# A change to a kernel

A Trainium2 kernel in raw Bass for eight cores. Each change is traced through the code before it is run; then its result is given, and at the end why.

## The inputs

From the reference program:

~~~python
kernel_name = 'mk_seq_postln_d1_jaxref_1024_541b17'
~~~

The reference program's inputs, by name, type and shape, before any split over the cores:

~~~text
L0_attn_x: float32 [8, 2048, 1024]
L0_attn_ln1_g: float32 [1024]
L0_attn_ln1_b: float32 [1024]
L0_attn_Wk: float32 [1024, 1024]
L0_attn_Wv: float32 [1024, 1024]
L0_attn_Wr: float32 [1024, 1024]
L0_attn_Wo: float32 [1024, 1024]
L0_attn_time_decay: float32 [1024]
L0_attn_time_first: float32 [1024]
L0_attn_mix_k: float32 [1024]
L0_attn_mix_v: float32 [1024]
L0_attn_mix_r: float32 [1024]
L0_attn_ln2_g: float32 [1024]
L0_attn_ln2_b: float32 [1024]
L0_attn_Wfk: float32 [1024, 4096]
L0_attn_Wfv: float32 [4096, 1024]
L0_attn_Wfr: float32 [1024, 1024]
L0_ffn_W_experts: float32 [8, 1024, 1024]
L0_ffn_b_experts: float32 [8, 1024]
L0_ffn_W_router: float32 [8, 1024]
L0_ffn_b_router: float32 [8]
~~~

## The kernel

This version passes the check below. Parts that the changes do not touch are left out, as marked.

~~~python
import numpy as np
import concourse.bass as bass
import concourse.mybir as mybir
from concourse.bass_utils import run_bass_kernel_spmd
F32 = mybir.dt.float32
BF16 = mybir.dt.bfloat16
I32 = mybir.dt.int32
U32 = mybir.dt.uint32
ALU = mybir.AluOpType
ACT = mybir.ActivationFunctionType
AX = mybir.AxisListType
D = 1024
NT = 8
L = 2048
C = 512
NC = L // C
NG = L // 128
F = 4096
E = 8
LNEPS = 1e-5
WKVEPS = 1e-8
ACT_SET_LN_EXP = 6
PAD = 60000.0
NR = 9
REG = 2048
HT = 22
NTILE = 2 * HT
XGR = 6
XTR = 3
RGR = 6
YOR = 4
NW = 5 * NC
def build_nc():
    nc = bass.Bass("TRN2", target_bir_lowering=False)
    def din(name, shape):
        return nc.dram_tensor(name, shape, F32, kind="ExternalInput").ap()
    def dint(name, shape, dt):
        return nc.dram_tensor(name, shape, dt, kind="Internal").ap()
# ... lines 39 to 50 left out
    brouter_h = din("b_router", [1, E])
    out_h = nc.dram_tensor("out", [L, D], F32, kind="ExternalOutput").ap()
# ... lines 53 to 62 left out
    MB = 17536
    CAP = 211808
    A0 = 12288
    cur = [0]
    def size_of(shape, dtype):
        return int(np.prod(shape[1:])) * (2 if dtype == BF16 else 4)
    def const_at(name, shape, dtype):
        off = cur[0]
        cur[0] = (off + size_of(shape, dtype) + 31) & ~31
        assert cur[0] <= A0, (name, cur[0])
        return nc.alloc_sbuf_tensor_at(name, shape, dtype, offset=MB + off)
    def at(name, shape, dtype, off):
        assert A0 + off + size_of(shape, dtype) <= CAP, (name, off)
        return nc.alloc_sbuf_tensor_at(name, shape, dtype, offset=MB + A0 + off)
# ... lines 77 to 82 left out
    iota_f = const_at("iota_f", [128, 128], F32)
    iota_p = const_at("iota_p", [128, 1], F32)
    ident_f = const_at("ident_f", [128, 128], F32)
    ident_b = const_at("ident_b", [128, 128], BF16)
    tri_b = const_at("tri_b", [128, 128], BF16)
    ones_b = const_at("ones_b", [128, 128], BF16)
    ones_f = const_at("ones_f", [1, 128], F32)
    wrt_sb = const_at("wrt_sb", [128, NT * E], F32)
    br_sb = const_at("br_sb", [1, E], F32)
    bexp_sb = const_at("bexp_sb", [E, D], BF16)
    carA = const_at("carA", [128, NT], F32)
    carB = const_at("carB", [128, NT], F32)
    st = [const_at(f"st{i}", [128, 12], F32) for i in range(2)]
    mv = [const_at(f"mv{i}", [128, 2], F32) for i in range(2)]
    ngm = [const_at(f"ngm{i}", [128, 1], F32) for i in range(2)]
# ... lines 98 to 102 left out
    lg = const_at("lg", [128, 8], F32)
# ... lines 104 to 115 left out
    t16 = const_at("t16", [128, 16], F32)
    rwsel = const_at("rwsel", [128, 2], F32)
    rank = const_at("rank", [128, 2], F32)
    ridx = const_at("ridx", [128, 2], F32)
    ridxu = [[const_at(f"ridxu{i}_{r}", [128, 1], U32) for r in range(2)] for i in range(2)]
    rowt = [[const_at(f"rowt{i}_{r}", [128, 4], F32) for r in range(2)] for i in range(2)]
    rwT_b = const_at("rwT_b", [E, 128], BF16)
    cnt = const_at("cnt", [128, 16], F32)
    cnti = const_at("cnti", [128, 16], I32)
    ntl = const_at("ntl", [128, 16], F32)
    inc_ = const_at("inc_", [128, 16], F32)
    ge16 = const_at("ge16", [128, 16], F32)
    gn16 = const_at("gn16", [128, 16], F32)
# ... lines 129 to 152 left out
    XP = C + 2
# ... lines 154 to 175 left out
    x3b = [at(f"x3b{i}", [128, D], BF16, 190496 + 2048 * i) for i in range(2)]
    x3T = at("x3T", [128, D], F32, 194592)
    Wxp = [at(f"Wxp{k}", [128, E * D], BF16, 16384 * k) for k in range(NT)]
    KORD = [4, 5, 6, 0, 1, 2, 3, 7]
    xg = [at(f"xg{i}", [128, D], BF16, 131104 + 2048 * i) for i in range(XGR)]
    xgT = [at(f"xgT{i}", [128, D], BF16, 143392 + 2048 * i) for i in range(XTR)]
    yo = [at(f"yo{i}", [128, D], F32, o) for i, o in enumerate((149536, 153632, 157728, 180256))]
    rg = [at(f"rg{i}", [128, D], F32, o) for i, o in enumerate((163872, 167968, 172064, 176160, 190496, 194592))]
    tabs = [at(f"tabs{r}", [HT, 512], F32, 180256 + 2048 * r) for r in range(2)]
    tabd = [at(f"tabd{r}", [HT, 3 * 128], F32, 184352 + 2048 * r) for r in range(2)]
    bank = [nc.alloc_psum_tensor(f"bank{i}", [128, 512], F32) for i in range(8)]
    Tb = [bank[i].bitcast(BF16) for i in range(2)]
    Tf = [bank[0], bank[1]]
    KB, VB, RB, WB = bank[2], bank[3], bank[4], [bank[6], bank[7]]
    KKB, RRB, FB = [bank[2], bank[3]], [bank[4], bank[5]], [bank[6], bank[7]]
    YB = [[bank[2 + 2 * i], bank[3 + 2 * i]] for i in range(3)]
    def sem(name):
        return nc.alloc_semaphore(name)
    col_ld, wrt_ld, br_ld, bexp_ld = sem("col_ld"), sem("wrt_ld"), sem("br_ld"), sem("bexp_ld")
    const, cdve, ewc, padset = sem("const"), sem("cdve"), sem("ewc"), sem("padset")
# ... lines 196 to 225 left out
    lgm, negs, exs = sem("lgm"), sem("negs"), sem("exs")
    rwds, rwtm, rwts, biasm, biase = (
        sem("rwds"), sem("rwtm"), sem("rwts"), sem("biasm"), sem("biase"))
# ... lines 229 to 238 left out
    def rows_of(h, g):
        return h[g * 128:(g + 1) * 128, :]
    def xtile(g):
        return xr[g - 2] if g in (2, 3) else xl[g % 2]
    def xtile_ld(g):
        return (xl_ld[g], 16) if g < 4 else (xl_ld[g % 2], 16 * (g // 2))
    def xnc(d, o, w):
        return xn[:, d * XP + o: d * XP + o + w]
    def ync(d, o, w):
        return yn[:, d * XP + o: d * XP + o + w]
    def blk(t, d):
        return t[:, d * C:(d + 1) * C]
    def wq(t, kt, o, w):
        return t[:, kt * D + o: kt * D + o + w]
    def halves(t, h):
        return t[:, h * C:(h + 1) * C]
    def u_ff(c, d):
        return 32 + d if c == 0 else 24 + 16 * c + d
    def u_rt(g, h):
        c, i = g // 4, g % 4
        return (48 + 16 * c if c < NC - 1 else 40 + 16 * c) + 2 * i + h
    def stages(c, idx):
        return [(s, 4 * c + i) for i in range(4) for s in (idx - 2 * i - 2,) if 0 <= s <= 4]
    def attn_t(c, d):
        lo = 2 if c == 0 else 0
        if c + 1 < NC and lo <= d < lo + 4:
            return [(c + 1, 2 * (d - lo)), (c + 1, 2 * (d - lo) + 1)]
        return []
    def attn_mix(c, d):
        if c + 1 == NC:
            return []
        if c == 0:
            return [[], [], [0], [1, 2], [3, 4], [5], [6], [7]][d]
        return [[0], [1], [2], [3], [4], [5], [6, 7], []][d]
# ... lines 273 to 276 left out
    def sq_src(h, off, w, n):
        return bass.AP(h.tensor, off, [[w, 128], [128 * w, NT], [1, n]])
    def sq_dst(t, o, n):
        return bass.AP(t, o, [[NT * D, 128], [D, NT], [1, n]])
    def load_xl(e, g):
        if g > 5:
            e.wait_ge(zs, g - 1)
        elif g > 3:
            e.wait_ge(zs, g - 3)
        e.dma_start(xtile(g)[:], rows_of(x_h, g)).then_inc(xtile_ld(g)[0], 16)
    def load_xr(e, g):
        if g > 1:
            e.wait_ge(wev, 2 * (g - 1))
        else:
            e.wait_ge(zs, 3 + g)
        e.dma_start(xr[g % 2][:], rows_of(x_h, g)).then_inc(xr_ld[g % 2], 16)
    def store_x2(e, g):
        e.wait_ge(wev, 2 * (g + 1))
        e.dma_start(rows_of(x2_hbm, g), xw[g % 2][:]).then_inc(x2_st[g % 2], 16)
    def store_z2(e, g):
        e.wait_ge(z2s, g + 1)
        e.dma_start(rows_of(z2_hbm, g), z2[g % 2][:]).then_inc(z2_st[g % 2], 16)
    def sync_prog(e):
        for g in range(4):
            load_xl(e, g)
        e.dma_start(cols[:], cols_h).then_inc(col_ld, 16)
        e.dma_start(wrt_sb[:], wrt_h).then_inc(wrt_ld, 16)
        e.dma_start(br_sb[:], brouter_h).then_inc(br_ld, 16)
        for g in range(4, 6):
            load_xl(e, g)
        e.wait_ge(padset, 2)
        for r in range(2):
            e.dma_start(bass.AP(tab_hbm[r].tensor, 0, [[NR * REG * 4 // 128, 128], [1, NR * REG * 4 // 128]]),
                        padt[:]).then_inc(tab_init[r], 16)
        for c in range(NC + 1):
            for d in range(NT):
# ... lines 313 to 322 left out
                if c == 4 and d == 0:
# ... lines 324 to 327 left out
                    e.dma_start(bass.AP(z2in, 0, [[4 * D, 128], [D, 4], [1, D]]),
                                bass.AP(z2_hbm.tensor, 0, [[D, 128], [128 * D, 4], [1, D]])).then_inc(z2in_ld, 16)
                    e.wait_ge(wfk_ca[1], 16)
                    e.dma_start(sq_dst(wring[1], 0, D), sq_src(wfk_b, D, F, D)).then_inc(ring_ld[1], 16)
# ... lines 332 to 362 left out
    def load_s(e, g):
        if g > 3:
            e.wait_ge(x3p_st[g % 4], 16 * (g // 4))
        e.wait_ge(x2_st[g % 2], 16 * (g // 2 + 1))
        e.dma_start(x3[g % 4][:], rows_of(x2_hbm, g)).then_inc(s_ld[g % 4], 16)
    def load_xh(e, g):
        for h in range(2):
            n = 2 * g + h
            if n > 1:
                e.wait_ge(xas, n - 1)
            e.dma_start(xh[h][:], x_h[g * 128:(g + 1) * 128, h * C:(h + 1) * C]).then_inc(xh_ld[h], 16)
    def store_x3b(e, g):
        e.wait_ge(x3c, g + 1)
        e.dma_start(rows_of(x3b_hbm, g), x3b[g % 2][:]).then_inc(x3b_st[g % 2], 16)
    def store_x3p(e, g):
        e.wait_ge(biase, 2 * (g + 1))
        e.dma_start(rows_of(x3p_hbm, g), x3[g % 4][:]).then_inc(x3p_st[g % 4], 16)
    def load_z2in(e, c):
        e.wait_ge(tp, u_ff(c - 1, 7) + 1)
        for i in range(2):
            e.wait_ge(z2_st[i], 16 * 2 * (c + 1))
        e.dma_start(bass.AP(z2in, 0, [[4 * D, 128], [D, 4], [1, D]]),
                    bass.AP(z2_hbm.tensor, c * C * D, [[D, 128], [128 * D, 4], [1, D]])).then_inc(z2in_ld, 16)
    def ff_sync(e):
        e.wait_ge(womm, 32)
# ... lines 388 to 392 left out
        for c in range(NC):
# ... lines 394 to 404 left out
            else:
                e.wait_ge(rrmm, 32)
                e.wait_ge(exp_ca, 16 * E)
                for k in (4, 5, 6):
                    load_plane(e, k, 0, E)
                load_plane(e, 7, 0, E // 2)
            for i in range(4):
                store_x3b(e, 4 * c + i)
                if i == 3:
                    store_x3p(e, 4 * c)
    def load_plane(e, k, lo, hi):
        e.dma_start(bass.AP(Wxp[k], lo * D, [[E * D, 128], [D, hi - lo], [1, D]]),
                    bass.AP(wexp_b.tensor, lo * D * D + k * 128 * D, [[D, 128], [D * D, hi - lo], [1, D]])
                    ).then_inc(wx_ld[k], 16)
    def moe_sync(e):
        e.wait_ge(ffe, 32)
        for k in range(3):
            load_plane(e, k, 0, E)
        for i in range(1, 4):
            store_x3p(e, 12 + i)
        load_plane(e, 3, 0, E)
        load_plane(e, 7, E // 2, E)
        for t in range(HT):
            e.wait_ge(yev, 2 * (t + 1))
            e.dma_start(y_hbm[t * 128:(t + 1) * 128, :], yo[t % YOR][:]).then_inc(y_st[t % YOR], 16)
        for i in range(YOR):
            e.wait_ge(o_st[i], 16 * sum(1 for t in range(HT, NTILE) if t % YOR == i))
    def pe_attn_t(e, c, d):
        n = 8 * c + d
        if d == 0:
            e.wait_ge(zs, 4 * (c + 1))
        if n > 1:
            e.wait_ge(te, n - 1)
        for i in range(4):
            m = e.transpose(Tb[n % 2][:, i * 128:(i + 1) * 128], z[i][:, d * 128:(d + 1) * 128], ident_b[:])
        m.then_inc(tp, 1)
    def pe_ff_t(e, c, d):
        n = u_ff(c, d)
        if d == 0:
            e.wait_ge(z2in_ld, 16 * (c + 1))
        e.wait_ge(te, n - 1)
        for i in range(4):
            m = e.transpose(Tb[n % 2][:, i * 128:(i + 1) * 128], z2in[:, i * D + d * 128: i * D + d * 128 + 128],
                            ident_b[:])
        m.then_inc(tp, 1)
    def pe_group(e, out, lhs, rhs, n, s, ready=None):
        for kt in range(n):
            if ready is not None:
                e.wait_ge(ready, kt + 1)
            m = e.matmul(out, lhs(kt), rhs(kt), start=(kt == 0), stop=(kt == n - 1))
        m.then_inc(s, 1)
    def pe_wo(e, c, d):
        n = 8 * c + d
        i, h = d // 2, d % 2
        if d == 0:
            e.wait_ge(ws, 8 * (c + 1))
            if c == 0:
                e.wait_ge(wo_ld, 16)
        if n > 1:
            e.wait_ge(wev, n - 1)
        pe_group(e, WB[h][:], lambda kt: wr_[c % 2][:, kt * C + i * 128: kt * C + i * 128 + 128],
                 lambda kt: wq(Wo_sb, kt, h * C, C), NT, womm)
# ... lines 467 to 500 left out
    def pe_stage(e, s, g):
        c = g // 4
        if s == 0:
            e.wait_ge(x3n, g + 1)
            for h in range(2):
                u = u_rt(g, h)
                e.wait_ge(te, u - 1)
                for j in range(4):
                    m = e.transpose(Tf[u % 2][:, j * 128:(j + 1) * 128],
                                    x3[g % 4][:, (4 * h + j) * 128:(4 * h + j + 1) * 128], ident_f[:])
                m.then_inc(tp, 1)
        elif s == 1:
            e.wait_ge(te, u_rt(g, 1) + 1)
            e.wait_ge(rre, 8 * (c + 1))
            if g == 0:
                e.wait_ge(wrt_ld, 16)
                e.wait_ge(br_ld, 16)
            else:
                e.wait_ge(rwts, g)
            for kt in range(NT):
                e.matmul(RRB[1][:, 0:8], x3T[:, kt * 128:(kt + 1) * 128], wrt_sb[:, kt * E:(kt + 1) * E],
                         start=(kt == 0), stop=False)
            e.matmul(RRB[1][:, 0:8], ones_f[0:1, :], br_sb[0:1, :], start=False, stop=True).then_inc(lgm, 1)
        elif s == 2:
            e.wait_ge(rwds, g + 1)
            e.matmul(RRB[1][:, 16:32], tri_b[:], oh[g % 2][:], start=True, stop=False)
            e.matmul(RRB[1][:, 16:32], ones_b[:], cum[:], start=False, stop=True)
            e.transpose(RRB[1][0:8, 128:256], rwd[:], ident_f[:]).then_inc(rwtm, 1)
        else:
            h = s - 3
            e.wait_ge(rwts, g + 1)
            e.wait_ge(rre, 8 * (c + 1))
            if g == 0 and h == 0:
                e.wait_ge(bexp_ld, 16)
            if 2 * g + h:
                e.wait_ge(biase, 2 * g + h)
            e.matmul(RRB[0][:, 0:C], rwT_b[0:E, :], bexp_sb[0:E, h * C:(h + 1) * C],
                     start=True, stop=True).then_inc(biasm, 1)
    def pe_ff(e):
        for c in range(NC):
            for j in range(32):
                q = j // 8
                n = 32 * c + j
                if j == 0:
                    e.wait_ge(yms, 8 * (c + 1))
                if j % 8 == 0:
                    w = 5 * c + q
                    e.wait_ge(ring_ld[w % 2], 16 * (w // 2 + 1))
                if n > 1:
                    e.wait_ge(relu, n - 1)
                elif n == 0:
                    e.wait_ge(eks, 32)
                else:
                    e.wait_ge(pvs, 32)
                slot = wring[(5 * c + q) % 2]
                pe_group(e, KKB[n % 2][:], lambda kt: wq(slot, kt, (j % 8) * 128, 128), lambda kt: blk(ym, kt), NT, kkmm)
                if c and j % 4 == 3:
                    for s, g in stages(c - 1, 8 + j // 4):
                        pe_stage(e, s, g)
            w = 5 * c + 4
            e.wait_ge(ring_ld[w % 2], 16 * (w // 2 + 1))
            if c == 0:
                e.wait_ge(qes, 32)
            else:
                e.wait_ge(biase, 8 * c)
                e.wait_ge(rwts, 4 * c)
            for k in range(8):
                n = 8 * c + k
                i, h = k // 2, k % 2
                if n > 1:
                    e.wait_ge(rre, n - 1)
                pe_group(e, RRB[h][:], lambda kt: ync(kt, 1 + i * 128, 128), lambda kt: wq(wring[w % 2], kt, h * C, C),
                         NT, rrmm)
            for k in range(8):
                n = 8 * c + k
                i, h = k // 2, k % 2
                if k == 0:
                    e.wait_ge(sq, 32 * (c + 1))
                    if c == 0:
                        for q in range(4):
                            e.wait_ge(wfv_ld[q], 16)
                        e.wait_ge(wev, 32)
                if n > 1:
                    e.wait_ge(ffe, n - 1)
                pe_group(e, FB[h][:], lambda j: kk[j][:, i * 128:(i + 1) * 128],
                         lambda j: wq(Wfv_q[j // 8], j % 8, h * C, C), 32, ffmm)
                if k == 0 and c + 1 < NC:
                    for d in range(NT):
                        pe_ff_t(e, c + 1, d)
                for s, g in stages(c, k):
                    pe_stage(e, s, g)
        for idx in range(8, 13):
            for s, g in stages(NC - 1, idx):
                pe_stage(e, s, g)
    def pe_index(e):
        e.wait_ge(rows, NG)
        e.matmul(RRB[1][:, 32:48], ones_b[:], cum[:], start=True, stop=True).then_inc(cntm, 1)
        e.wait_ge(blks, 1)
        for r in range(2):
            m = e.transpose(RRB[1][0:1, 256 + 128 * r: 384 + 128 * r], eoff[:, r:r + 1], ident_f[:])
        m.then_inc(eofm, 1)
        e.wait_ge(tabc, 1)
        e.wait_ge(ffe, 32)
        for r in range(2):
            for w in range(3):
                m = e.transpose(FB[0][:, (3 * r + w) * HT:(3 * r + w + 1) * HT], tabd[r][:, w * 128:(w + 1) * 128],
                                ident_f[0:HT, 0:HT])
        m.then_inc(tabm, 1)
    def pe_xt(e, t):
        e.wait_ge(xg_ld[t % XGR], 16 * (t // XGR + 1))
        if t > 1:
            e.wait_ge(xte, t - 1)
        for kt in range(NT):
            m = e.transpose(Tb[t % 2][:, kt * 128:(kt + 1) * 128], xg[t % XGR][:, kt * 128:(kt + 1) * 128], ident_b[:])
        m.then_inc(xtp, 1)
    def pe_moe(e):
        e.wait_ge(idxs, 2)
        e.wait_ge(eoffs, 1)
        e.wait_ge(relu, 32 * NC)
        e.wait_ge(te, u_rt(NG - 1, 1) + 1)
        pe_xt(e, 0)
        for t in range(NTILE):
# ... lines 623 to 628 left out
            with e.register() as slot_reg:
# ... lines 630 to 632 left out
                for i, kt in enumerate(KORD):
                    if t == 0:
                        e.wait_ge(wx_ld[kt], 32 if kt == 7 else 16)
                    for h in range(2):
                        m = e.matmul(YB[t % 3][h][:], xgT[t % XTR][:, kt * 128:(kt + 1) * 128],
# ... lines 638 to 645 left out
    def pe_prog(e):
        e.wait_ge(cdve, 1)
        pe_attention(e)
        e.wait_ge(cdve, 3)
        e.wait_ge(const, NCONST)
        pe_ff(e)
        pe_index(e)
        pe_moe(e)
    def act_ln_small(e, mvt, rst, ngt):
        e.activation(rst[:, 0:1], mvt[:, 1:2], ACT.Ln, bias=lneps[:, 0:1])
        e.drain()
        e.activation(rst[:, 0:1], rst[:, 0:1], ACT.Exp, scale=-0.5)
        e.drain()
        e.activation(rst[:, 1:2], ngt[:, 0:1], ACT.Identity, scale=rst[:, 0:1])
        e.drain()
    def act_z(e, g):
        e.wait_ge(bn1, g + 1)
        act_ln_small(e, mv[g % 2], rs[g % 2], ngm[g % 2])
        if g % 4 == 0 and g:
            e.wait_ge(tp, 8 * (g // 4))
        e.activation(z[g % 4][:], xtile(g)[:], ACT.Identity, scale=rs[g % 2][:, 0:1],
                     bias=rs[g % 2][:, 1:2]).then_inc(zs, 1)
    def act_evac(e, c, d):
        n = 8 * c + d
        e.wait_ge(tp, n + 1)
        if c:
            e.wait_ge(mix, 8 * (c - 1) + d + 1)
            e.copy(xnc(d, 0, 1), xnc(d, C, 1))
            e.drain()
        e.activation(xnc(d, 1, C), Tb[n % 2][:, 0:C], ACT.Identity, scale=g1[:, d:d + 1],
                     bias=b1[:, d:d + 1]).then_inc(te, 1)
    def act_ff_evac(e, c, d):
        n = u_ff(c, d)
        e.wait_ge(tp, n + 1)
        if c:
            if d == 0:
                e.wait_ge(yms, 8 * c)
                e.wait_ge(rrmm, 8 * c)
            e.copy(ync(d, 0, 1), ync(d, C, 1))
            e.drain()
        elif d == 0:
            e.wait_ge(ynz, 1)
        e.activation(ync(d, 1, C), Tb[n % 2][:, 0:C], ACT.Identity, scale=g2[:, d:d + 1],
                     bias=b2[:, d:d + 1]).then_inc(te, 1)
    def act_z2(e, g):
        e.wait_ge(bn2, g + 1)
        act_ln_small(e, mv2[g % 2], rs2[g % 2], ngm2[g % 2])
        if g > 1:
            e.wait_ge(z2_st[g % 2], 16 * (g // 2))
        e.activation(z2[g % 2][:], xw[g % 2][:], ACT.Identity, scale=rs2[g % 2][:, 0:1],
                     bias=rs2[g % 2][:, 1:2]).then_inc(z2s, 1)
    def act_ek(e, n):
        e.wait_ge(kmm, n + 1)
        if n > 1:
            e.wait_ge(scb, n - 1)
        e.activation(ek[n % 2][:], KB[:], ACT.Exp).then_inc(eks, 1)
    def act_lnb(e, n):
        e.wait_ge(scb, n + 1)
        e.copy(carB[:, n % NT: n % NT + 1], Bs[n % 2][:, C - 1:C]).then_inc(carb, 1)
        e.drain()
        e.activation(Bs[n % 2][:], Bs[n % 2][:], ACT.Ln, bias=wkveps[:, 0:1]).then_inc(lnb, 1)
    def act_q(e, n):
        e.wait_ge(rmm, n + 1)
        if n > 1:
            e.wait_ge(ws, n - 1)
        e.activation(qs[n % 2][:], RB[:], ACT.Exp, scale=-1.0).then_inc(qes, 1)
        e.drain()
        e.activation(qs[n % 2][:], qs[n % 2][:], ACT.Ln, bias=1.0).then_inc(l1s, 1)
    def act_rc(e, n):
        e.wait_ge(lsum, n + 1)
        e.activation(qs[n % 2][:], qs[n % 2][:], ACT.Exp, scale=-1.0).then_inc(rcs, 1)
# ... lines 717 to 742 left out
    def act_stage(e, s, g):
        if s == 0:
            if g:
                e.wait_ge(lgm, g)
            for h in range(2):
                u = u_rt(g, h)
                e.wait_ge(tp, u + 1)
                e.copy(x3T[:, h * C:(h + 1) * C], Tf[u % 2][:]).then_inc(te, 1)
        elif s == 1:
            e.wait_ge(negs, g + 1)
            e.activation(ex8[:], mx8[:], ACT.Exp, bias=negm[:, 0:1]).then_inc(exs, 1)
    def act_ln3(e, g):
        e.wait_ge(bn3, g + 1)
        act_ln_small(e, mv2[g % 2], rs2[g % 2], ngm2[g % 2])
        e.activation(x3[g % 4][:], x3[g % 4][:], ACT.Identity, scale=rs2[g % 2][:, 0:1],
                     bias=rs2[g % 2][:, 1:2]).then_inc(x3n, 1)
    def act_ff(e):
        for c in range(NC):
# ... lines 761 to 769 left out
            for s in range(8 + 2):
                e.drain()
                if s < 8:
# ... lines 773 to 775 left out
                    e.wait_ge(rrmm, n + 1)
                    e.activation(rrt[s % 3][:], RRB[s % 2][:], ACT.Exp, scale=-1.0).then_inc(rre, 1)
                if 1 <= s < 9:
                    e.activation(rrt[(s - 1) % 3][:], rrt[(s - 1) % 3][:], ACT.Ln, bias=1.0)
                if s >= 2:
                    k = s - 2
                    e.activation(halves(rr[k // 2], k % 2), rrt[k % 3][:], ACT.Exp, scale=-1.0).then_inc(rrs, 1)
            for k in range(8):
                if k == 0 and c + 1 < NC:
                    for d in range(NT):
                        act_ff_evac(e, c + 1, d)
                if k % 2 == 1:
                    act_ln3(e, 4 * c + k // 2)
                for s, g in stages(c, k):
                    act_stage(e, s, g)
        for idx in range(8, 13):
            for s, g in stages(NC - 1, idx):
                act_stage(e, s, g)
    def act_moe(e):
        def evac(t):
            e.wait_ge(xtp, t + 1)
            if t >= XTR:
                e.wait_ge(pmm, t - XTR + 1)
            e.copy(xgT[t % XTR][:], Tb[t % 2][:]).then_inc(xte, 1)
        evac(0)
        for t in range(NTILE):
            if t + 1 < NTILE:
                evac(t + 1)
            if t > HT:
                act_fin(e, t - 1)
        act_fin(e, NTILE - 1)
    def act_fin(e, t):
        k = t - HT
        e.wait_ge(bn4, k + 1)
        act_ln_small(e, mv[k % 2], rs[k % 2], ngm[k % 2])
        e.activation(yo[t % YOR][:], yo[t % YOR][:], ACT.Identity, scale=rs[k % 2][:, 0:1],
                     bias=rs[k % 2][:, 1:2]).then_inc(lno, 1)
    def act_prog(e):
        e.add_instruction(mybir.InstLoadActFuncSet(
            name=e.bass.get_next_instruction_name(), act_func_set_id=ACT_SET_LN_EXP, ins=[], outs=[]))
        e.wait_ge(const, 3)
        for g in range(4):
            act_z(e, g)
        e.wait_ge(const, NCONST)
        e.wait_ge(col_ld, 16)
        e.activation(tdtmp[:], td, ACT.Exp)
# ... lines 822 to 827 left out
    def dve_stats(e, src, stt, mvt, ngt, s):
        e.bn_stats(stt[:, 0:6], src[:, 0:C])
        e.bn_stats(stt[:, 6:12], src[:, C:D])
        e.drain()
        e.bn_aggr(mvt[:], stt[:])
        e.drain()
        e.tensor_scalar(ngt[:], mvt[:, 0:1], -1.0, None, ALU.mult).then_inc(s, 1)
    def dve_ln1(e, g):
        s, v = xtile_ld(g)
        e.wait_ge(s, v)
        if g > 1:
            e.wait_ge(zs, g - 1)
        dve_stats(e, xtile(g), st[g % 2], mv[g % 2], ngm[g % 2], bn1)
    def mix_one(e, dst, m, c, d, s):
        e.scalar_tensor_tensor(blk(dst[c % 2], d), blk(xm_r[c % 2], d), m[:, d:d + 1], xnc(d, 0, C),
                               ALU.mult, ALU.add).then_inc(s, 1)
    def dve_dx(e, c, d):
        e.wait_ge(te, 8 * c + d + 1)
        if c > 1 and d == 0:
            e.wait_ge(rmm, 8 * (c - 1))
        e.tensor_tensor(blk(xm_r[c % 2], d), xnc(d, 1, C), xnc(d, 0, C), ALU.subtract)
        e.drain()
    def dve_mix(e, c, d):
        dve_dx(e, c, d)
        mix_one(e, xm_k, mk, c, d, mixk)
        mix_one(e, xm_v, mvv, c, d, mixv)
        mix_one(e, xm_r, mr, c, d, mix)
    def dve_scan(e, n):
# ... lines 856 to 868 left out
        else:
            ia, ib = carA[:, d:d + 1], carB[:, d:d + 1]
            e.wait_ge(carb, 8 * (c - 1) + d + 1)
        e.tensor_tensor_scan(Bs[n % 2][:], ew_b, ek[n % 2][:], ib, ALU.mult, ALU.add).then_inc(scb, 1)
        e.tensor_tensor_scan(As[n % 2][:], ew_b, pp[n % 2][:], ia, ALU.mult, ALU.add)
    def dve_lsum(e, n):
        e.wait_ge(lnb, n + 1)
        e.wait_ge(l1s, n + 1)
        e.tensor_tensor(qs[n % 2][:], qs[n % 2][:], Bs[n % 2][:], ALU.add).then_inc(lsum, 1)
    def dve_w(e, n):
        c, d = n // NT, n % NT
        e.wait_ge(rcs, n + 1)
        if c > 1 and d == 0:
            e.wait_ge(womm, 8 * (c - 1))
        if n == 0:
            for r in range(2):
                e.wait_ge(tab_init[r], 16)
        e.tensor_copy(carA[:, d:d + 1], As[n % 2][:, C - 1:C])
        e.tensor_tensor(blk(wr_[c % 2], d), As[n % 2][:], qs[n % 2][:], ALU.mult).then_inc(ws, 1)
    def dve_resid(e, c, d):
# ... lines 889 to 891 left out
        if h == 0:
            e.wait_ge(xr_ld[g % 2], 16 * (g // 2 + 1))
            if g > 1:
                e.wait_ge(z2s, g - 1)
                e.wait_ge(x2_st[g % 2], 16 * (g // 2))
        e.tensor_tensor(halves(xw[g % 2], h), WB[h][:], halves(xr[g % 2], h), ALU.add).then_inc(wev, 1)
        e.drain()
        e.bn_stats(st2[g % 2][:, 6 * h:6 * h + 6], halves(xw[g % 2], h))
# ... lines 900 to 904 left out
    def dve_ym(e, c, d):
        n = u_ff(c, d)
        e.wait_ge(te, n + 1)
        if c and d == 0:
            e.wait_ge(kkmm, 32 * c)
        e.tensor_tensor(blk(ym, d), ync(d, 1, C), ync(d, 0, C), ALU.add).then_inc(yms, 1)
    def dve_attention(e):
        for d in range(NT):
# ... lines 913 to 934 left out
        for d in range(NT):
            dve_resid(e, NC - 1, d)
            dve_ym(e, 0, d)
    def dve_stage(e, s, g):
        if s == 1:
            e.wait_ge(lgm, g + 1)
            e.tensor_copy(lg[:], RRB[1][:, 0:8])
            e.drain()
            e.max(mx8[:], lg[:])
            e.drain()
            e.tensor_scalar(negm[:], mx8[:, 0:1], -1.0, None, ALU.mult).then_inc(negs, 1)
            e.max_index(ix8[:], mx8[:], lg[:])
            e.drain()
            e.tensor_copy(ixf[:], ix8[:, 0:2])
# ... lines 949 to 965 left out
            e.drain()
            e.scalar_tensor_tensor(rwd[:], o12[:, 0:8], pw[:, 0:1], rwd[:], ALU.mult, ALU.add).then_inc(rwds, 1)
        elif s == 2:
            e.wait_ge(rwtm, g + 1)
# ... lines 970 to 984 left out
                e.tensor_scalar(rowt[g % 2][r][:, 0:1], iota_p[:], float(g * 128), None, ALU.add)
                e.tensor_copy(rowt[g % 2][r][:, 2:3], ridx[:, 0:1])
            e.drain()
            for r in range(2):
                i = e.tensor_copy(rowt[g % 2][r][:, 1:2], rwsel[:, r:r + 1])
            i.then_inc(rows, 1)
            if g:
                e.wait_ge(biasm, 2 * g)
            e.tensor_copy(rwT_b[:], RRB[1][0:8, 128:256]).then_inc(rwts, 1)
        elif s >= 3:
            h = s - 3
            e.wait_ge(biasm, 2 * g + h + 1)
            e.wait_ge(x3c, g + 1)
            e.tensor_tensor(halves(x3[g % 4], h), RRB[0][:, 0:C], halves(x3[g % 4], h), ALU.add).then_inc(biase, 1)
    def dve_ff(e):
        for c in range(NC):
            for j in range(32):
                e.wait_ge(relu, 32 * c + j + 1)
                e.tensor_tensor(kk[j][:], kk[j][:], kk[j][:], ALU.mult).then_inc(sq, 1)
                if c and j % 4 == 3:
                    for s, g in stages(c - 1, 8 + j // 4):
                        dve_stage(e, s, g)
            for k in range(8):
                n = 8 * c + k
                g, h = 4 * c + k // 2, k % 2
                if k == 0:
                    e.wait_ge(rrs, 8 * (c + 1))
                e.wait_ge(ffmm, n + 1)
                if n > 1:
                    e.wait_ge(x3a, n - 1)
                e.tensor_tensor(t1[n % 2][:], FB[h][:], halves(rr[k // 2], h), ALU.mult).then_inc(ffe, 1)
                e.wait_ge(x3a, n + 1)
                e.bn_stats(st2[g % 2][:, 6 * h:6 * h + 6], halves(x3[g % 4], h))
                if h == 1:
                    if g > 1:
                        e.wait_ge(x3n, g - 1)
                    e.drain()
                    e.bn_aggr(mv2[g % 2][:], st2[g % 2][:])
                    e.drain()
                    e.tensor_scalar(ngm2[g % 2][:], mv2[g % 2][:, 0:1], -1.0, None, ALU.mult).then_inc(bn3, 1)
                if c + 1 < NC and k in (1, 2):
                    for d in range(4 * (k - 1), 4 * k):
                        dve_ym(e, c + 1, d)
                for s, g in stages(c, k):
                    dve_stage(e, s, g)
        for idx in range(8, 13):
            for s, g in stages(NC - 1, idx):
                dve_stage(e, s, g)
    def dve_index(e):
        def role(t, r):
            return t[:, 8 * r:8 * r + 8]
        e.wait_ge(cntm, 1)
        e.tensor_scalar(cnt[:], RRB[1][:, 32:48], 127.0, None, ALU.add)
        e.drain()
        e.tensor_copy(cnti[:], cnt[:])
        e.drain()
        e.tensor_single_scalar(cnti[:], cnti[:], 7, ALU.arith_shift_right)
        e.drain()
        e.tensor_copy(ntl[:], cnti[:])
        e.drain()
        for r in range(2):
            e.tensor_tensor_scan(role(inc_, r), ones8[:], role(ntl, r), 0.0, ALU.mult, ALU.add)
        e.drain()
        e.tensor_scalar(ge16[:], inc_[:], iota_p[:, 0:1], None, ALU.is_le)
        e.drain()
        e.tensor_tensor(gn16[:], ge16[:], ntl[:], ALU.mult)
        e.tensor_reduce(et[:], bass.AP(ge16, 0, [[16, 128], [8, 2], [1, 8]]), AX.X, ALU.add)
        e.drain()
        e.tensor_reduce(it[:], bass.AP(gn16, 0, [[16, 128], [8, 2], [1, 8]]), AX.X, ALU.add)
        e.tensor_scalar(eoff[:], et[:], 7.0, None, ALU.min)
        e.drain()
        e.tensor_scalar(it[:], it[:], iota_p[:, 0:1], -1.0, ALU.subtract, ALU.mult)
        e.drain()
        e.tensor_scalar(it[:], it[:], 15.0, None, ALU.min)
        e.drain()
        e.scalar_tensor_tensor(blk_f[:], et[:], 16.0, it[:], ALU.mult, ALU.add)
        e.tensor_scalar(eoff[:], eoff[:], float(D), None, ALU.mult)
        e.drain()
        for r in range(2):
            i = e.tensor_copy(blk_u[r][:], blk_f[:, r:r + 1])
        i.then_inc(blks, 1)
        e.tensor_scalar(dlt[:], ntl[:, 0:8], 128.0, -float(REG), ALU.mult, ALU.add)
        e.wait_ge(eofm, 1)
        e.tensor_copy(eoff_i[:], RRB[1][0:1, 256:512]).then_inc(eoffs, 1)
        for r in range(2):
            e.wait_ge(tab_ld, 32)
            i = e.tensor_copy(bass.AP(tabd[r], 0, [[384, HT], [128, 3], [1, 128]]),
                              bass.AP(tabs[r], 0, [[512, HT], [1, 3], [4, 128]]))
        i.then_inc(tabc, 1)
        e.wait_ge(tabm, 1)
        for r in range(2):
            e.tensor_copy(tok_u[r][:], FB[0][:, 66 * r: 66 * r + HT])
            i = e.tensor_copy(rwc[r][:], FB[0][:, 66 * r + HT: 66 * r + 2 * HT])
        i.then_inc(idxs, 1)
        e.tensor_copy(code[:], FB[0][:, 66 + 2 * HT: 66 + 3 * HT])
        e.drain()
        e.tensor_copy(yid[:], code[:])
        for x in range(1, E):
            e.drain()
            e.tensor_scalar(ytmp[:], code[:], float(REG * x), dlt[:, x - 1:x], ALU.is_ge, ALU.mult)
            e.drain()
            e.tensor_tensor(yid[:], yid[:], ytmp[:], ALU.add)
        e.drain()
        e.tensor_copy(yid_u[:], yid[:]).then_inc(idxs, 1)
    def dve_moe(e):
        for t in range(NTILE):
            r, k = (0, t) if t < HT else (1, t - HT)
            for h in range(2):
                if h == 0:
                    e.wait_ge(pmm, t + 1)
                    e.wait_ge(rg_ld[t % RGR], 16 * (t // RGR + 1))
                    if t >= YOR:
                        p = t - YOR
                        if p < HT:
                            e.wait_ge(y_st[t % YOR], 16 * (p // YOR + 1))
                        else:
                            e.wait_ge(o_st[t % YOR], 16 * sum(1 for q in range(HT, p + 1) if q % YOR == t % YOR))
                e.scalar_tensor_tensor(halves(yo[t % YOR], h), YB[t % 3][h][:], rwc[r][:, k:k + 1],
                                       halves(rg[t % RGR], h), ALU.mult, ALU.add).then_inc(yev, 1)
            if r:
                if k > 1:
                    e.wait_ge(lno, k - 1)
                e.drain()
                dve_stats(e, yo[t % YOR], st[k % 2], mv[k % 2], ngm[k % 2], bn4)
    def dve_prog(e):
        e.wait_ge(const, 2)
        e.tensor_scalar(ident_b[:], iota_f[:], iota_p[:, 0:1], None, ALU.is_equal).then_inc(cdve, 1)
        for g in range(4):
            dve_ln1(e, g)
        e.tensor_scalar(ident_f[:], iota_f[:], iota_p[:, 0:1], None, ALU.is_equal).then_inc(cdve, 1)
        e.tensor_scalar(tri_b[:], iota_f[:], iota_p[:, 0:1], None, ALU.is_gt).then_inc(cdve, 1)
        e.wait_ge(const, NCONST)
        e.wait_ge(col_ld, 16)
        dve_attention(e)
        dve_ff(e)
        dve_index(e)
        dve_moe(e)
    NCONST = 13
    def cast_load(e, dst, src, s):
        e.dma_start(dst, src).then_inc(s, 16)
    def pool_casts(e, k):
        if k < 4:
            cast_load(e, bass.AP(wfk_b.tensor, k * D, [[F, D], [1, D]]), bass.AP(Wfk_h.tensor, k * D, [[F, D], [1, D]]),
                      wfk_ca[k])
        elif k == 4:
            cast_load(e, wfr_b, Wfr_h, wfr_ca)
        elif k < 9:
            q = k - 5
            cast_load(e, wfv_b[q * D:(q + 1) * D, :], Wfv_h[q * D:(q + 1) * D, :], wfv_ca[q])
        else:
            ex = k - 9
            cast_load(e, wexp_b[ex], WexpT_h[ex], exp_ca)
    def pool_attention(e):
        for k in range(9):
            e.wait_ge(kmm, 3 * k + 4)
            pool_casts(e, k)
        e.wait_ge(tp, 32)
        e.wait_ge(zs, 16)
        e.wait_ge(mix, 32)
        e.memset(bass.AP(yn, 0, [[NT * XP, 128], [XP, NT], [1, 1]]), 0.0).then_inc(ynz, 1)
    def pool_xadd(e, g):
        e.wait_ge(s_ld[g % 4], 16 * (g // 4 + 1))
        for h in range(2):
            e.wait_ge(xh_ld[h], 16 * (g + 1))
            e.tensor_tensor(halves(x3[g % 4], h), xh[h][:], halves(x3[g % 4], h), ALU.add).then_inc(xas, 1)
    def pool_stage(e, s, g):
        if s == 2:
            e.wait_ge(rows, g + 1)
            for r in range(2):
                e.indirect_dma_start(tab_hbm[r], bass.IndirectOffsetOnAxis(ridxu[g % 2][r][:], 0),
                                     rowt[g % 2][r][:], None).then_inc(sc_st[g % 2][r], 16)
    def pool_ff(e):
        for c in range(NC):
            if c:
                for m in range(5):
                    for s, g in stages(c - 1, 8 + m):
                        pool_stage(e, s, g)
            for i in range(4):
                pool_xadd(e, 4 * c + i)
            if c == 0:
                e.wait_ge(kkmm, 24)
            for k in ((9, 10), (11, 12, 13), (14, 15, 16), ())[c]:
                pool_casts(e, k)
            for k in range(8):
                n = 8 * c + k
                g, h = 4 * c + k // 2, k % 2
                e.wait_ge(ffe, n + 1)
                e.tensor_tensor(halves(x3[g % 4], h), t1[n % 2][:], halves(x3[g % 4], h), ALU.add).then_inc(x3a, 1)
                if h == 1:
                    e.wait_ge(x3n, g + 1)
                    if g > 1:
                        e.wait_ge(x3b_st[g % 2], 16 * (g // 2))
                    e.tensor_copy(x3b[g % 2][:], x3[g % 4][:]).then_inc(x3c, 1)
                for s, g in stages(c, k):
                    pool_stage(e, s, g)
        for idx in range(8, 13):
            for s, g in stages(NC - 1, idx):
                pool_stage(e, s, g)
    def pool_moe(e):
        last_row = e.to_reg(L - 1)
        last_y = e.to_reg(HT * 128 - 1)
        e.wait_ge(blks, 1)
        for i in range(2):
            for r in range(2):
                e.wait_ge(sc_st[i][r], 16 * 8)
        for i in range(2):
            e.wait_ge(x3b_st[i], 16 * 8)
        for r in range(2):
            src = bass.AP(tab_hbm[r].tensor, 0, [[512, NR * 16], [1, 512]])
            e.indirect_dma_start(tabs[r][:], None, src, bass.IndirectOffsetOnAxis(blk_u[r][0:HT, :], 0)
                                 ).then_inc(tab_ld, 16)
        e.wait_ge(idxs, 1)
        def gather_x(t):
            r, k = (0, t) if t < HT else (1, t - HT)
            if t >= XGR:
                e.wait_ge(xtp, t - XGR + 1)
            e.indirect_dma_start(xg[t % XGR][:], None, x3b_hbm, bass.IndirectOffsetOnAxis(tok_u[r][:, k:k + 1], 0),
                                 bounds_check=last_row, oob_is_err=False).then_inc(xg_ld[t % XGR], 16)
        def gather_r(t):
            r, k = (0, t) if t < HT else (1, t - HT)
            if t >= RGR:
                e.wait_ge(yev, 2 * (t - RGR + 1))
            if t == 0:
                for i in range(4):
                    e.wait_ge(x3p_st[i], 16 * 4)
            if t == HT:
                e.wait_ge(idxs, 2)
                for i in range(YOR):
                    e.wait_ge(y_st[i], 16 * sum(1 for q in range(HT) if q % YOR == i))
            if r == 0:
                e.indirect_dma_start(rg[t % RGR][:], None, x3p_hbm, bass.IndirectOffsetOnAxis(tok_u[0][:, k:k + 1], 0),
                                     bounds_check=last_row, oob_is_err=False).then_inc(rg_ld[t % RGR], 16)
            else:
                e.indirect_dma_start(rg[t % RGR][:], None, y_hbm, bass.IndirectOffsetOnAxis(yid_u[:, k:k + 1], 0),
                                     bounds_check=last_y, oob_is_err=False).then_inc(rg_ld[t % RGR], 16)
        def scatter(t):
            k = t - HT
            e.wait_ge(lno, k + 1)
            e.indirect_dma_start(out_h, bass.IndirectOffsetOnAxis(tok_u[1][:, k:k + 1], 0), yo[t % YOR][:], None,
                                 bounds_check=last_row, oob_is_err=False).then_inc(o_st[t % YOR], 16)
        for t in range(5):
            gather_x(t)
            if t > 1:
                gather_r(t - 2)
        for t in range(NTILE):
            if t + 3 == HT:
                for k in range(t + 5, t + 9):
                    gather_x(k)
            elif t + 5 < NTILE and not HT - 3 < t <= HT:
                gather_x(t + 5)
            if t + 3 < NTILE:
                gather_r(t + 3)
            if t - 3 >= HT:
                scatter(t - 3)
        for t in range(NTILE - 3, NTILE):
            scatter(t)
    def pool_prog(e):
        e.iota(iota_f[:], [[1, 128]], channel_multiplier=0, allow_small_or_imprecise_dtypes=True).then_inc(const, 1)
        e.iota(iota_p[:], [[1, 1]], channel_multiplier=1, allow_small_or_imprecise_dtypes=True).then_inc(const, 1)
        e.memset(lneps[:], LNEPS).then_inc(const, 1)
        for h in range(2):
            for dst, src, s in [(Wk_sb, Wk_h, wk_ld), (Wv_sb, Wv_h, wv_ld), (Wr_sb, Wr_h, wr_ld)]:
                cast_load(e, sq_dst(dst, h * C, C), sq_src(src, h * C, D, C), s[h])
        cast_load(e, sq_dst(Wo_sb, 0, D), sq_src(Wo_h, 0, D, D), wo_ld)
        cast_load(e, bexp_sb[:], bexp_h, bexp_ld)
        e.memset(wkveps[:], WKVEPS).then_inc(const, 1)
        e.memset(ones_b[:], 1.0).then_inc(const, 1)
        e.memset(ones_f[:], 1.0).then_inc(const, 1)
        e.memset(ones8[:], 1.0).then_inc(const, 1)
        e.memset(cum[:], 0.0).then_inc(const, 1)
        e.memset(bass.AP(xn, 0, [[NT * XP, 128], [XP, NT], [1, 1]]), 0.0).then_inc(const, 1)
        for i in range(2):
            for r in range(2):
                e.memset(rowt[i][r][:], 0.0).then_inc(const, 1)
        e.memset(padt[:], 0.0).then_inc(padset, 1)
        e.wait_ge(padset, 1)
        e.memset(bass.AP(padt, 0, [[NR * REG * 4 // 128, 128], [4, NR * REG // 128]]), PAD).then_inc(padset, 1)
        pool_attention(e)
        pool_ff(e)
# ... lines 1264 to 1266 left out
        def _(eng):
            sync_prog(eng)
        @blkk.gpsimd
        def _(eng):
            pool_prog(eng)
        @blkk.tensor
        def _(eng):
            pe_prog(eng)
        @blkk.vector
        def _(eng):
            dve_prog(eng)
        @blkk.scalar
        def _(eng):
            act_prog(eng)
# ... lines 1281 to 1284 left out
    def col(name):
        return np.asarray(inputs[name]).reshape(NT, 128).T
# ... lines 1287 to 1314 left out
~~~

## The check

Each version is built for the chip and then run in the instruction-level simulator with its race detector on. The run must end, and the outputs must be finite and agree with the reference within bounds. A version can fail by a data race, a semaphore race, a deadlock, NaN or inf, wrong values, a read of memory that it has not written, or a refusal by the build. The simulator fills memory that was never written with NaN and refuses most reads of bytes that still belong to an earlier tile. The race detector takes semaphore waits and drains, with what follows from them, as order. Queue order serves between TensorE's matmuls and transposes, except in the row-tile case below; on another engine it does not order a compute instruction's write after an earlier compute instruction's read, whatever the distance. It also counts as data races, when nothing orders them, two engines on one PSUM bank and 32-partition quadrant, reads included; two matmuls from different row tiles of one tiling mode into one bank and quadrant; and two Pool instructions in which different Q7 cores both read or both write the same 16 partitions, the cores being counted from each operand's start partition. A wait on an engine's compute instruction covers its earlier compute instructions. Most reads of SBUF or PSUM bytes last written under another tensor's name are refused, padding included.

## Change 1, to the kernel above

~~~diff
--- before.py
+++ after.py
@@ -28,7 +28,7 @@
 XGR = 6
 XTR = 3
 RGR = 6
-YOR = 4
+YOR = 5
 NW = 5 * NC
 def build_nc():
     nc = bass.Bass("TRN2", target_bir_lowering=False)
@@ -86,9 +86,8 @@
     ident_b = const_at("ident_b", [128, 128], BF16)
     tri_b = const_at("tri_b", [128, 128], BF16)
     ones_b = const_at("ones_b", [128, 128], BF16)
-    ones_f = const_at("ones_f", [1, 128], F32)
     wrt_sb = const_at("wrt_sb", [128, NT * E], F32)
-    br_sb = const_at("br_sb", [1, E], F32)
+    br_sb = const_at("br_sb", [128, E], F32)
     bexp_sb = const_at("bexp_sb", [E, D], BF16)
     carA = const_at("carA", [128, NT], F32)
     carB = const_at("carB", [128, NT], F32)
@@ -119,7 +118,7 @@
     ridx = const_at("ridx", [128, 2], F32)
     ridxu = [[const_at(f"ridxu{i}_{r}", [128, 1], U32) for r in range(2)] for i in range(2)]
     rowt = [[const_at(f"rowt{i}_{r}", [128, 4], F32) for r in range(2)] for i in range(2)]
-    rwT_b = const_at("rwT_b", [E, 128], BF16)
+    rwT_b = [const_at(f"rwT_b{i}", [E, 128], BF16) for i in range(2)]
     cnt = const_at("cnt", [128, 16], F32)
     cnti = const_at("cnti", [128, 16], I32)
     ntl = const_at("ntl", [128, 16], F32)
@@ -179,7 +178,7 @@
     KORD = [4, 5, 6, 0, 1, 2, 3, 7]
     xg = [at(f"xg{i}", [128, D], BF16, 131104 + 2048 * i) for i in range(XGR)]
     xgT = [at(f"xgT{i}", [128, D], BF16, 143392 + 2048 * i) for i in range(XTR)]
-    yo = [at(f"yo{i}", [128, D], F32, o) for i, o in enumerate((149536, 153632, 157728, 180256))]
+    yo = [at(f"yo{i}", [128, D], F32, o) for i, o in enumerate((149536, 153632, 157728, 180256, 184352))]
     rg = [at(f"rg{i}", [128, D], F32, o) for i, o in enumerate((163872, 167968, 172064, 176160, 190496, 194592))]
     tabs = [at(f"tabs{r}", [HT, 512], F32, 180256 + 2048 * r) for r in range(2)]
     tabd = [at(f"tabd{r}", [HT, 3 * 128], F32, 184352 + 2048 * r) for r in range(2)]
@@ -253,12 +252,21 @@
     def halves(t, h):
         return t[:, h * C:(h + 1) * C]
     def u_ff(c, d):
-        return 32 + d if c == 0 else 24 + 16 * c + d
+        if c == 0:
+            return 32 + d
+        return 24 + 16 * c + (d if d < 6 else d + 2)
     def u_rt(g, h):
         c, i = g // 4, g % 4
-        return (48 + 16 * c if c < NC - 1 else 40 + 16 * c) + 2 * i + h
+        if c == NC - 1:
+            return 40 + 16 * c + 2 * i + h
+        return 40 + 16 * c + (6 if i == 0 else 8 + 2 * i) + h
     def stages(c, idx):
-        return [(s, 4 * c + i) for i in range(4) for s in (idx - 2 * i - 2,) if 0 <= s <= 4]
+        out = []
+        for i in range(3, -1, -1):
+            pos = idx - 2 * i - 2
+            if 0 <= pos <= 5 and pos != 3:
+                out.append((pos if pos < 3 else pos - 1, 4 * c + i))
+        return out
     def attn_t(c, d):
         lo = 2 if c == 0 else 0
         if c + 1 < NC and lo <= d < lo + 4:
@@ -301,7 +309,7 @@
             load_xl(e, g)
         e.dma_start(cols[:], cols_h).then_inc(col_ld, 16)
         e.dma_start(wrt_sb[:], wrt_h).then_inc(wrt_ld, 16)
-        e.dma_start(br_sb[:], brouter_h).then_inc(br_ld, 16)
+        e.dma_start(br_sb[:], bass.AP(brouter_h.tensor, 0, [[0, 128], [1, E]])).then_inc(br_ld, 16)
         for g in range(4, 6):
             load_xl(e, g)
         e.wait_ge(padset, 2)
@@ -408,20 +416,24 @@
                 for k in (4, 5, 6):
                     load_plane(e, k, 0, E)
                 load_plane(e, 7, 0, E // 2)
-            for i in range(4):
+            for i in range(4 if c + 1 < NC else 3):
                 store_x3b(e, 4 * c + i)
-                if i == 3:
-                    store_x3p(e, 4 * c)
+            if c + 1 < NC:
+                store_x3p(e, 4 * c)
     def load_plane(e, k, lo, hi):
         e.dma_start(bass.AP(Wxp[k], lo * D, [[E * D, 128], [D, hi - lo], [1, D]]),
                     bass.AP(wexp_b.tensor, lo * D * D + k * 128 * D, [[D, 128], [D * D, hi - lo], [1, D]])
                     ).then_inc(wx_ld[k], 16)
     def moe_sync(e):
+        store_x3p(e, 12)
         e.wait_ge(ffe, 32)
-        for k in range(3):
+        for k in range(2):
             load_plane(e, k, 0, E)
-        for i in range(1, 4):
-            store_x3p(e, 12 + i)
+        store_x3b(e, 15)
+        store_x3p(e, 13)
+        load_plane(e, 2, 0, E)
+        store_x3p(e, 14)
+        store_x3p(e, 15)
         load_plane(e, 3, 0, E)
         load_plane(e, 7, E // 2, E)
         for t in range(HT):
@@ -514,13 +526,12 @@
             e.wait_ge(rre, 8 * (c + 1))
             if g == 0:
                 e.wait_ge(wrt_ld, 16)
-                e.wait_ge(br_ld, 16)
             else:
                 e.wait_ge(rwts, g)
             for kt in range(NT):
-                e.matmul(RRB[1][:, 0:8], x3T[:, kt * 128:(kt + 1) * 128], wrt_sb[:, kt * E:(kt + 1) * E],
-                         start=(kt == 0), stop=False)
-            e.matmul(RRB[1][:, 0:8], ones_f[0:1, :], br_sb[0:1, :], start=False, stop=True).then_inc(lgm, 1)
+                m = e.matmul(RRB[1][:, 0:8], x3T[:, kt * 128:(kt + 1) * 128], wrt_sb[:, kt * E:(kt + 1) * E],
+                             start=(kt == 0), stop=(kt == NT - 1))
+            m.then_inc(lgm, 1)
         elif s == 2:
             e.wait_ge(rwds, g + 1)
             e.matmul(RRB[1][:, 16:32], tri_b[:], oh[g % 2][:], start=True, stop=False)
@@ -534,7 +545,7 @@
                 e.wait_ge(bexp_ld, 16)
             if 2 * g + h:
                 e.wait_ge(biase, 2 * g + h)
-            e.matmul(RRB[0][:, 0:C], rwT_b[0:E, :], bexp_sb[0:E, h * C:(h + 1) * C],
+            e.matmul(RRB[0][:, 0:C], rwT_b[g % 2][0:E, :], bexp_sb[0:E, h * C:(h + 1) * C],
                      start=True, stop=True).then_inc(biasm, 1)
     def pe_ff(e):
         for c in range(NC):
@@ -584,12 +595,12 @@
                     e.wait_ge(ffe, n - 1)
                 pe_group(e, FB[h][:], lambda j: kk[j][:, i * 128:(i + 1) * 128],
                          lambda j: wq(Wfv_q[j // 8], j % 8, h * C, C), 32, ffmm)
-                if k == 0 and c + 1 < NC:
-                    for d in range(NT):
+                if k < 4 and c + 1 < NC:
+                    for d in range(2 * k, 2 * k + 2):
                         pe_ff_t(e, c + 1, d)
                 for s, g in stages(c, k):
                     pe_stage(e, s, g)
-        for idx in range(8, 13):
+        for idx in range(8, 14):
             for s, g in stages(NC - 1, idx):
                 pe_stage(e, s, g)
     def pe_index(e):
@@ -781,14 +792,14 @@
                     k = s - 2
                     e.activation(halves(rr[k // 2], k % 2), rrt[k % 3][:], ACT.Exp, scale=-1.0).then_inc(rrs, 1)
             for k in range(8):
-                if k == 0 and c + 1 < NC:
-                    for d in range(NT):
+                if k < 4 and c + 1 < NC:
+                    for d in range(2 * k, 2 * k + 2):
                         act_ff_evac(e, c + 1, d)
                 if k % 2 == 1:
                     act_ln3(e, 4 * c + k // 2)
                 for s, g in stages(c, k):
                     act_stage(e, s, g)
-        for idx in range(8, 13):
+        for idx in range(8, 14):
             for s, g in stages(NC - 1, idx):
                 act_stage(e, s, g)
     def act_moe(e):
@@ -801,9 +812,10 @@
         for t in range(NTILE):
             if t + 1 < NTILE:
                 evac(t + 1)
-            if t > HT:
-                act_fin(e, t - 1)
-        act_fin(e, NTILE - 1)
+            if t > HT + 1:
+                act_fin(e, t - 2)
+        for t in range(NTILE - 2, NTILE):
+            act_fin(e, t)
     def act_fin(e, t):
         k = t - HT
         e.wait_ge(bn4, k + 1)
@@ -938,7 +950,9 @@
     def dve_stage(e, s, g):
         if s == 1:
             e.wait_ge(lgm, g + 1)
-            e.tensor_copy(lg[:], RRB[1][:, 0:8])
+            if g == 0:
+                e.wait_ge(br_ld, 16)
+            e.tensor_tensor(lg[:], RRB[1][:, 0:8], br_sb[:], ALU.add)
             e.drain()
             e.max(mx8[:], lg[:])
             e.drain()
@@ -988,9 +1002,9 @@
             for r in range(2):
                 i = e.tensor_copy(rowt[g % 2][r][:, 1:2], rwsel[:, r:r + 1])
             i.then_inc(rows, 1)
-            if g:
-                e.wait_ge(biasm, 2 * g)
-            e.tensor_copy(rwT_b[:], RRB[1][0:8, 128:256]).then_inc(rwts, 1)
+            if g > 1:
+                e.wait_ge(biasm, 2 * (g - 1))
+            e.tensor_copy(rwT_b[g % 2][:], RRB[1][0:8, 128:256]).then_inc(rwts, 1)
         elif s >= 3:
             h = s - 3
             e.wait_ge(biasm, 2 * g + h + 1)
@@ -1022,12 +1036,12 @@
                     e.bn_aggr(mv2[g % 2][:], st2[g % 2][:])
                     e.drain()
                     e.tensor_scalar(ngm2[g % 2][:], mv2[g % 2][:, 0:1], -1.0, None, ALU.mult).then_inc(bn3, 1)
-                if c + 1 < NC and k in (1, 2):
-                    for d in range(4 * (k - 1), 4 * k):
+                if c + 1 < NC and k < 4:
+                    for d in range(2 * k, 2 * k + 2):
                         dve_ym(e, c + 1, d)
                 for s, g in stages(c, k):
                     dve_stage(e, s, g)
-        for idx in range(8, 13):
+        for idx in range(8, 14):
             for s, g in stages(NC - 1, idx):
                 dve_stage(e, s, g)
     def dve_index(e):
@@ -1119,7 +1133,7 @@
         dve_ff(e)
         dve_index(e)
         dve_moe(e)
-    NCONST = 13
+    NCONST = 12
     def cast_load(e, dst, src, s):
         e.dma_start(dst, src).then_inc(s, 16)
     def pool_casts(e, k):
@@ -1156,7 +1170,7 @@
     def pool_ff(e):
         for c in range(NC):
             if c:
-                for m in range(5):
+                for m in range(6):
                     for s, g in stages(c - 1, 8 + m):
                         pool_stage(e, s, g)
             for i in range(4):
@@ -1177,7 +1191,7 @@
                     e.tensor_copy(x3b[g % 2][:], x3[g % 4][:]).then_inc(x3c, 1)
                 for s, g in stages(c, k):
                     pool_stage(e, s, g)
-        for idx in range(8, 13):
+        for idx in range(8, 14):
             for s, g in stages(NC - 1, idx):
                 pool_stage(e, s, g)
     def pool_moe(e):
@@ -1249,7 +1263,6 @@
         cast_load(e, bexp_sb[:], bexp_h, bexp_ld)
         e.memset(wkveps[:], WKVEPS).then_inc(const, 1)
         e.memset(ones_b[:], 1.0).then_inc(const, 1)
-        e.memset(ones_f[:], 1.0).then_inc(const, 1)
         e.memset(ones8[:], 1.0).then_inc(const, 1)
         e.memset(cum[:], 0.0).then_inc(const, 1)
         e.memset(bass.AP(xn, 0, [[NT * XP, 128], [XP, NT], [1, 1]]), 0.0).then_inc(const, 1)
~~~

### Trace

1. Hunks in order.
 - `YOR` goes 4→5 (yo ring, y_st/o_st indices), and yo[4] is placed at 184352.
 - `ones_f` goes; br_sb becomes [128,E]; rwT_b becomes two buffers.
 - `u_ff`, `u_rt` are renumbered (tp/te, banks 0/1). `stages` gains a gap at pos 3 and descending i.
 - The br_sb load uses a stride-0 source.
 - ff_sync/moe_sync: the last x3b/x3p stores and planes 0–2 are reordered.
 - The PE router group loses its bias matmul; PE s3/s4 use rwT_b[g%2]; `pe_ff_t`, `act_ff_evac` and `dve_ym` run two per k for k<4; the tail becomes range(8,14).
 - `act_fin` runs one tile later. DVE adds br_sb and has a looser biasm wait.
 - NCONST becomes 12 and Pool's range 6.

2. Constants. ones_f cost 512 bytes, br_sb stays 32 bytes, rwT_b adds 256: the area shrinks. The const increments are iota 2, lneps, wkveps, ones_b, ones8, cum, xn, rowt 4, so 12, equal to NCONST. No printed line still names ones_f.

3. Do the unit numbers match the issue order?
 - For c=0, ff units of chunk 1 are 40..45, then 48, 49; u_rt gives 46,47 for i=0, then 50,51, 52,53, 54,55. u_ff(2,0)=56 follows.
 - PE issues k=0: 40,41; k=1: 42,43; k=2: 44,45, then s0 of i=0 (idx 2, pos 0): 46,47; k=3: 48,49; k=4: s0 of i=1: 50,51.
 - ACT repeats that order, evac first and stages last.
 - Middle: c=2 has 72..77, 78,79, 80,81, 82..87. Last: 88..95; pe_moe waits te 96.
 - Unit 48 waits te 47, so unit 46, same bank, is evacuated. The numbering holds.

4. Do the moved transposes form a cycle? PE's s0 at k=2 waits `x3n`, from act_ln3 at ACT k=1, which needs bn3 of DVE k=1. DVE at k=1 waits ffmm, x3a and te for units 42,43, all from k≤1. DVE's ym at k=3 waits te 50; ACT evacuates 48,49 at k=3 before its ln3. `load_z2in` waits tp u_ff(c-1,7)+1, now at PE k=3; Pool blocks on x3b_st only for a store two groups back, so nothing PE needs by k=3 waits on a current-chunk store. The call's place in ff_sync is left out, but PE at k=0 already needed that load in the old order. No cycle shows.

5. Overwrites for those moves: ACT at d==0 waits `yms` 8(c+1) and `rrmm` 8(c+1) before touching yn; DVE at d==0 waits `kkmm` 32(c+1) before ym. Both still stand at the first of the split pieces.

6. Stage schedule by hand:
 - idx 6: i=2 s0, i=1 s2, i=0 s3.
 - idx 7: i=2 s1, i=0 s4.
 - idx 8: i=3 s0, i=2 s2, i=1 s3.
 - idx 10: i=3 s2, i=2 s3.
 - idx 13: i=3 s4.

 The tail range reaches 13, and j//4 reaches idx 15 in the next chunk. Pool acts only on s2, last at idx 10. All biases finish at j=23, before the R matmuls' `biase` 8c.

7. Waits through that schedule. PE s1(g) waits `rwts` g, from DVE s2(g-1) one idx earlier. PE s2 waits rwds from DVE s1 one idx earlier. s3(1) at idx 8 waits biase 2, from s4(0) at idx 7. ACT s0(2) at idx 6 waits lgm 2, from PE idx 5. All are earlier in every queue.

8. Could store_x3p block ring loads? The biases of i=1,2,3 now end at j=7,15,23, formerly j=3,11,19: the same q each time (0,1,2). No later ring slot is needed than before. load_ring itself is left out.

9. Is rwT_b safe? Bias for g reads rwT_b[g%2]; the next write is g+2, which waits `biasm, 2 * (g - 1)` at that group, meaning both halves of the earlier group are done. PE s4(g-2) is at idx 2i+3, the DVE write at 2i+4. Readers wait `rwts, g + 1`. For g=0 and 1 each buffer is fresh.

10. PSUM banks. Bank 5: PE rewrites it in s1 only after rwts g, whose increment is the last DVE read of the bank; s2 waits rwds, after the lg read. Bank 4 goes through biasm/biase and rre. In bank 5 each accumulation group closes before the next start, so a bit clear cannot break one. pe_index follows s3 of g=15, which waited rwts 16.

11. Router bias. The tensor_tensor takes one PSUM input and one SBUF input, both from partition 0; the Trainium skill's PSUM page allows VectorE at most one PSUM tensor input. br_sb is fully loaded across 128 partitions, and DVE waits `br_ld` at g==0. A repeated source is legal for a DMA. The sum is the same value as before.

12. moe_sync. Planes 0 and 1 used to follow x3c 16; that wait now comes after them. What could lie under them that Pool still reads after ffe 32, such as t1? The layout lines are left out. The printed waits point to weights: planes 0–3 were gated by ffe, 4–6 by rrmm, and 131104 is 32 past a 16384 multiple, as yn's padding would give if Wfv, wring, z2in, ym, yn and rr fill it. Wfv_q totals 65536 bytes, planes 0–3 exactly, and PE's reads of it precede ffe 32. A residual risk, not a finding. The stores stay in x3c/biase order and all sixteen of each are issued; counts 128 and 64 hold.

13. yo[4] spans 184352..188448, over tabd0 and tabd1, ending before x3b at 190496. tabd is read by PE, and DVE waits `tabm` before writing yo at t=4. DVE's own tabd writes lie many drains back. Older users of those bytes (t1, xh or rrt, position left out) are behind x3a and rrs, which DVE waited on. Each yo is written whole before it is read.

14. Ring of five. t=5 waits y_st[0]≥16; t=27 waits the store of t=22: one o_st[2] increment, and the sum over q gives 1. The moe_sync end sums use the same rule. The y_st/o_st allocation is left out.

15. Delayed act_fin. Fin(22) runs at t=24, fin(41) at t=43, then 42 and 43: all are covered. DVE k waits lno k-1, that is fin(t-2), at ACT loop t after evac(t+1). That evac needs pmm t-1 and xtp t+2; DVE issued yev for t before its lno wait, so PE and Pool can go on. DVE t also needs scatter(t-5), at Pool trip t-2, whose own wait is lno of that tile. No cycle. mv and ngm slots are guarded by that lno wait; rs slots have drains between.

16. Forecast. No printed line gives a fault. The riskiest access is yo[4] over tabd, closed by `e.wait_ge(tabm, 1)`; next is plane 0/1 loading before x3c 16, resting on an unseen layout. A pass is expected.

Verdict before the run: it passes the check (chance of passing: 86 in 100).

### Result

The version passed the check. It also gave the right result on a Trainium2 chip.

## Why change 1 passed

A near version deadlocked:

~~~text
DeadlockException: Deadlock detected!
simulate(): machine quiescent with 5 timeline(s) still parked — deadlock:
  Core 0: DVE is stuck at I-8904 (EventSemaphore, just before kernel.py:860): const (Sem104) is 12 and must be >= 13. Everything found on this core that adds to it has run; PL I-725 (Memset, kernel.py:1271) is the last in program order.
  Core 0: ACT is stuck at I-11807 (EventSemaphore, just before kernel.py:833): const (Sem104) is 12 and must be >= 13. Everything found on this core that adds to it has run; PL I-725 (Memset, kernel.py:1271) is the last in program order.
[cut]
~~~

From that version to this one:

~~~diff
--- before.py
+++ after.py
@@ -119,5 +119,5 @@
     ridxu = [[const_at(f"ridxu{i}_{r}", [128, 1], U32) for r in range(2)] for i in range(2)]
     rowt = [[const_at(f"rowt{i}_{r}", [128, 4], F32) for r in range(2)] for i in range(2)]
-    rwT_b = const_at("rwT_b", [E, 128], BF16)
+    rwT_b = [const_at(f"rwT_b{i}", [E, 128], BF16) for i in range(2)]
     cnt = const_at("cnt", [128, 16], F32)
     cnti = const_at("cnti", [128, 16], I32)
@@ -546,5 +546,5 @@
             if 2 * g + h:
                 e.wait_ge(biase, 2 * g + h)
-            e.matmul(RRB[0][:, 0:C], rwT_b[0:E, :], bexp_sb[0:E, h * C:(h + 1) * C],
+            e.matmul(RRB[0][:, 0:C], rwT_b[g % 2][0:E, :], bexp_sb[0:E, h * C:(h + 1) * C],
                      start=True, stop=True).then_inc(biasm, 1)
     def pe_ff(e):
@@ -1003,7 +1003,7 @@
                 i = e.tensor_copy(rowt[g % 2][r][:, 1:2], rwsel[:, r:r + 1])
             i.then_inc(rows, 1)
-            if g:
-                e.wait_ge(biasm, 2 * g)
-            e.tensor_copy(rwT_b[:], RRB[1][0:8, 128:256]).then_inc(rwts, 1)
+            if g > 1:
+                e.wait_ge(biasm, 2 * (g - 1))
+            e.tensor_copy(rwT_b[g % 2][:], RRB[1][0:8, 128:256]).then_inc(rwts, 1)
         elif s >= 3:
             h = s - 3
@@ -1134,5 +1134,5 @@
         dve_index(e)
         dve_moe(e)
-    NCONST = 13
+    NCONST = 12
     def cast_load(e, dst, src, s):
         e.dma_start(dst, src).then_inc(s, 16)
~~~

The place that could most easily have broken is the const count. The change drops `e.memset(ones_f[:], 1.0).then_inc(const, 1)`, one of 13 increments. The increments left are the two iotas, lneps, wkveps, ones_b, ones8, cum, the xn memset and four rowt memsets: 12. `NCONST = 12` matches, so `e.wait_ge(const, NCONST)` in `dve_prog`, `act_prog` and `pe_prog` can be met.

The near version lacked that memset as well, yet kept `NCONST = 13`. Its message names the result: "const (Sem104) is 12 and must be >= 13", with DVE and ACT stuck and every found adder already run, the last a Pool Memset. The cut message lists five parked timelines but does not show the other three; In `pe_prog` the wait on `NCONST` follows `pe_attention(e)`, so PE likely stops before it, on work those two never do. The rule comes from the code and the message: a threshold above the total of a semaphore's increments is never reached.

The other three hunks double-buffer `rwT_b`. The new `e.wait_ge(biasm, 2 * (g - 1))` covers both bias matmuls of group g-2, the last readers of `rwT_b[g % 2]`. They have no part in the wait that the message names, but by the code they are needed too. With one buffer, `dve_stage` s2 of g would wait `biasm` 2g inside a chunk. The second half of g-1 comes from PE's s4(g-1), one idx later, and that waits for a `biase` from DVE's s3(g-1), which the new `stages` puts after s2(g) at the same idx. `NCONST = 12` alone would therefore have left a second deadlock; the run shown stops too early to reach it.

The trace in hindsight. Step 2 decided the place the near version broke: it counted the increments to 12 and matched NCONST. A recount of the units, stage indices, ring sums and lno, pmm and xtp thresholds agrees with the code. Step 16 named `yo[4]` over tabd as the riskiest access rather than the count, though step 2 had closed the latter. Steps 4, 8, 10, 12, 13 and 14 touch left-out lines; steps 12 and 13 guess at what lay under planes 0 and 1 and under `yo[4]`. The pass, in the simulator and with the right result on the chip, shows no fault from these layouts in those runs; it does not show the unseen lines themselves.

To carry over. When a change removes an instruction that increments a shared setup semaphore, recount every remaining increment and compare the total with each wait's threshold, here `NCONST`.
